# A change to a kernel

A Trainium2 kernel in Tile. Each change is traced through the code before it is run; then its result is given, and at the end why.

## The inputs

From the reference program:

~~~python
kernel_name = 'mk_cond_seq_d2_seqx_r2_d6ee20'
~~~

The reference program's inputs, by name, type and shape:

~~~text
x: float32 [4, 1024, 512]
cond_1024: float32 [4, 512]
mask_BxSxSx11_ik0: int32 [4, 1024, 1024, 11]
L0_cond_W_self: float32 [512, 1024]
L0_cond_b_self: float32 [512]
L0_cond_w_bias: float32 [11]
L0_cond_b_bias: float32 []
L0_cond_Wq: float32 [2, 512, 512]
L0_cond_bq: float32 [2, 512]
L0_cond_Wk: float32 [2, 512, 512]
L0_cond_bk: float32 [2, 512]
L0_cond_Wout: float32 [2, 16, 32, 512]
L0_cond_bout: float32 [2, 512]
L1_cond_W_mod: float32 [512, 3072]
L1_cond_b_mod: float32 [3072]
L1_cond_W_qkv: float32 [512, 3072]
L1_cond_W_out: float32 [1024, 512]
L1_cond_b_out: float32 [512]
L1_cond_W1: float32 [512, 2048]
L1_cond_b1: float32 [2048]
L1_cond_W2: float32 [2048, 512]
L1_cond_b2: float32 [512]
~~~

## The kernel

This version passes the check below. Parts that the changes do not touch are left out, as marked.

~~~python
from contextlib import ExitStack
import numpy as np
import concourse.bacc as bacc
import concourse.bass as bass
import concourse.tile as tile
from concourse import mybir
from concourse._compat import with_exitstack
from concourse.bass_utils import run_bass_kernel_spmd
from concourse.masks import make_identity
F32 = mybir.dt.float32
I32 = mybir.dt.int32
AF = mybir.ActivationFunctionType
ALU = mybir.AluOpType
AX = mybir.AxisListType
PSUM = bass.MemoryType.PSUM
P = 128
S = 1024
F = 512
FC = F // P
NT = S // P
GH, GD, NG, NL = 16, 32, 20, 11
GHC = P // GD
GCH = GH // GHC
NEG = 9000000000000000.0
H, D = 16, 64
INNER = H * D
MLP = 2048
MC = MLP // P
NGRP = 4
EPS = 1e-05
# ... lines 31 to 57 left out
):
    nc = tc.nc
    B = cond.shape[0]
    NTA = B * NT
    KV = B * NG
    def row(ap):
        return ap.unsqueeze(0)
    def evac(k, o, i):
        if k % 2 == 0:
            nc.scalar.copy(o, i)
        else:
            nc.vector.tensor_copy(o, i)
    cst = ctx.enter_context(tc.tile_pool(name="cst", bufs=1))
    ident = cst.tile([P, P], F32, name="ident")
    make_identity(nc, ident)
    eps = cst.tile([P, 1], F32, name="eps")
    nc.vector.memset(eps, EPS)
    def one_hot(k, b):
        return ident[32 * k : 32 * k + B, 32 * k + b : 32 * k + b + 1].to_broadcast([B, P])
    N_VEC = FC + 2 * FC + 2 * FC + MC + 6 * FC
    V_SELF, V_K, V_Q, V_1, V_MOD = 0, FC, 3 * FC, 5 * FC, 5 * FC + MC
    vecs = cst.tile([P, N_VEC], F32, name="vecs")
    modT = cst.tile([P, 4 * FC, B], F32, name="modT")
    SH_A, SC_A, SH_M, SC_M = 0, FC, 2 * FC, 3 * FC
    gates = cst.tile([P, F], F32, name="gates")
    mv1 = cst.tile([P, NTA, 2], F32, name="mv1")
    mv2 = cst.tile([P, NTA, 2], F32, name="mv2")
    rs1 = cst.tile([P, NTA], F32, name="rs1")
    rs2 = cst.tile([P, NTA], F32, name="rs2")
    def statistics(xt, mv, pool):
        st = pool.tile([P, 6], F32, name="st", tag="st", bufs=2)
        nc.vector.bn_stats(st, xt)
        nc.vector.bn_aggr(mv, st)
    def rstd(rs, mv, a, b):
        nc.scalar.activation(rs[:, a:b], mv[:, a:b, 1], AF.Sqrt, bias=eps)
        nc.vector.reciprocal(rs[:, a:b], rs[:, a:b])
    def spread(k, b, pg):
        nc.tensor.matmul(pg, lhsT=one_hot(k, b), rhs=gates[32 * k : 32 * k + B, :], start=True, stop=True)
        return pg
    x1d = [tc.dram_tile([P, F], F32, name=f"x1d{i}") for i in range(NTA)]
    x2d = [tc.dram_tile([P, F], F32, name=f"x2d{i}") for i in range(NTA)]
    with ExitStack() as gctx:
        KC0 = GH * 2 * NG // P
        HF = GH * NG
        gp = gctx.enter_context(tc.tile_pool(name="gp", bufs=1))
        kp = gp.tile([P, B, FC, 2 * HF], F32, name="kp")
        qbB = gp.tile([P, B, 2 * HF], F32, name="qbB")
        vb = gp.tile([P, B, KC0, P], F32, name="vb")
        qrB = gp.tile([P, B, F], F32, name="qrB")
        bsB = gp.tile([P, F], F32, name="bsB")
        wx = gp.tile([P, FC, F], F32, name="wx")
        scT = gp.tile([P, FC, 32], F32, name="scT")
        wb = gp.tile([P, NL], F32, name="wb")
        bb = gp.tile([P, 1], F32, name="bb")
        bmB = gp.tile([P, F], F32, name="bmB")
        boB = gp.tile([P, F], F32, name="boB")
        with ExitStack() as sctx:
            sp = sctx.enter_context(tc.tile_pool(name="sp", bufs=1))
            sps = sctx.enter_context(tc.tile_pool(name="sps", bufs=4, space=PSUM))
            mps = sctx.enter_context(tc.tile_pool(name="mps", bufs=2, space=PSUM))
            vcq = sp.tile([KV, 2 * F], F32, name="vcq")
            cnd = sp.tile([B, F], F32, name="cnd")
# ... lines 120 to 124 left out
            wq_in = sp.tile([P, FC, F], F32, name="wq_in")
            for t, src in ((wx, w_selfT[:F]), (wq_in, w_selfT[F:])):
                nc.sync.dma_start(t, src.rearrange("(c p) f -> p c f", p=P))
            rows = sp.tile([N_VEC, P], F32, name="rows")
# ... lines 129 to 137 left out
            for d in range(2):
                for src in (gwkT, gwq, gwoT):
                    t = sp.tile([P, FC, F], F32, name=f"w{d}", tag=f"w{len(ws)}")
                    nc.sync.dma_start(t, src[d].rearrange("(c p) f -> p c f", p=P))
                    ws.append(t)
            gboB = sp.tile([KV, 2, F], F32, name="gboB")
# ... lines 144 to 148 left out
            pv = sps.tile([P, F], F32, name="pv", tag="s")
            nc.tensor.transpose(pv[:, :N_VEC], rows, ident[:N_VEC, :N_VEC])
            nc.vector.tensor_copy(vecs, pv[:, :N_VEC])
            silu = sp.tile([B, F], F32, name="silu")
            nc.scalar.activation(silu, cnd, AF.Silu)
            condT = sp.tile([P, FC, B], F32, name="condT")
            nc.vector.memset(scT, 0.0)
            for t, src in ((condT, cnd), (scT[:, :, :B], silu)):
                pc = sps.tile([P, FC, B], F32, name="pc", tag="s")
# ... lines 158 to 160 left out
            pq = sps.tile([P, F], F32, name="pq", tag="s")
# ... lines 162 to 165 left out
            qrows = sp.tile([B, F], F32, name="qrows")
            nc.vector.tensor_copy(qrows, pq[:B])
            for b in range(B):
                pr = sps.tile([P, F], F32, name="pr", tag="s")
                nc.tensor.matmul(pr, lhsT=one_hot(0, b), rhs=qrows, start=True, stop=True)
                evac(b, qrB[:, b, :], pr)
            nz = sp.tile([KV, 1], F32, name="nz")
# ... lines 173 to 175 left out
            vcqT = sp.tile([P, 2 * FC, KV], F32, name="vcqT")
            for h in range(2):
                pt = sps.tile([P, FC, P], F32, name="pt", tag="s")
# ... lines 179 to 182 left out
            sfT = sp.tile([P, FC, KV], F32, name="sfT")
            for c in range(FC):
                pf = sps.tile([P, F], F32, name="pf", tag="s")
# ... lines 186 to 197 left out
            spr = sp.tile([KV, B, 2, GH, 2, NG], F32, name="spr")
# ... lines 199 to 205 left out
            own = sp.tile([P, KC0, GHC, GD], F32, name="own")
# ... lines 207 to 220 left out
            for d in range(2):
                wk, wq, wo = ws[3 * d : 3 * d + 3]
                pk = sps.tile([P, GCH, KV], F32, name="pk", tag="s")
# ... lines 224 to 232 left out
                po = sps.tile([P, F], F32, name="pvr", tag="s")
# ... lines 234 to 237 left out
                v = sp.tile([KV, F], F32, name="vrow", tag="vrow", bufs=2)
                nc.vector.tensor_tensor(v, po[:KV], gboB[:, d, :], ALU.add)
                vrow.append(v)
                kh = sp.tile([P, GCH, KV], F32, name="kh", tag="kh", bufs=2)
# ... lines 242 to 247 left out
                kbd = sp.tile([P, GCH, B, GHC, NG], F32, name="kbd", tag="kbd", bufs=2)
# ... lines 249 to 254 left out
                def placed(t, c):
                    return t.rearrange("p b (h d m) -> p b h d m", d=2, m=NG)[:, :, c * GHC : (c + 1) * GHC, d, :]
                for c in range(GCH):
                    flat = kbd[:, c].rearrange("p b h m -> p (b h m)")
                    for f in range(FC):
                        pw = sps.tile([P, B, GHC, NG], F32, name="pw", tag="s")
# ... lines 261 to 268 left out
                    pb = sps.tile([P, B, GHC, NG], F32, name="pb", tag="s")
# ... lines 270 to 277 left out
            for b in range(B):
                pv2 = mps.tile([P, KC0, P], F32, name="pv2", tag="m")
# ... lines 280 to 289 left out
        rp = ctx.enter_context(tc.tile_pool(name="rp", bufs=1, side="right", reuse_waits="tile"))
        qp = ctx.enter_context(tc.tile_pool(name="qp", bufs=1, side="right", reuse_waits="tile"))
        VB = 4
        xl, hT, wqk, wv, qT, kT, w1g, part = {}, {}, {}, {}, {}, {}, {}, {}
        NORM = ((x1d, mv1, rs1, SH_A, SC_A), (x2d, mv2, rs2, SH_M, SC_M))
        def norm_load(st, k):
            for i in range(k * VB, (k + 1) * VB):
                t = rp.tile([P, F], F32, name="xl", tag="xl", bufs=VB)
                nc.sync.dma_start(t, NORM[st][0][i])
                xl[st, i] = t
        def norm_row(st, i):
            _, mv, rs, _, _ = NORM[st]
            nc.vector.tensor_scalar(
                xl[st, i], xl[st, i], mv[:, i, 0:1], rs[:, i : i + 1], ALU.subtract, ALU.mult
            )
        def norm_rows(st, k):
            for i in range(k * VB, (k + 1) * VB):
                norm_row(st, i)
        def norm_T(st, k, c, bank, on_act=True):
# ... lines 309 to 312 left out
            elif c == 0:
                hT[st, k] = rp.tile([P, FC, VB * P], F32, name="hT", tag="hT", bufs=2)
# ... lines 315 to 324 left out
        def load_w(held, key, tag, src, cols):
            t = rp.tile([P, FC, 2, P], F32, name=tag, tag=tag, bufs=1 if tag == "wv" else 2)
            for k, col in enumerate(cols):
                nc.sync.dma_start(t[:, :, k, :], src[:, col : col + P].rearrange("(c p) f -> p c f", p=P))
            held[key] = t
        def load_qk(b, gp):
            load_w(wqk, (b, gp), "wqk", w_qkv, (gp * P, INNER + gp * P))
        def load_v(b, g):
            col = 2 * INNER + g * 2 * P
            load_w(wv, (b, g), "wv", w_qkv, (col, col + P))
        def load_w1(i, tag):
            load_w(w1g, i, tag, w1, (i * P, MLP // 2 + i * P))
        def mm_qk(b, gp, k, n, half, bank):
            held = (qT, kT)[k]
            if (b, gp) not in held:
                held[b, gp] = qp.tile([P, S], F32, name="qk"[k] + "T", tag="qk"[k] + "T", bufs=2)
# ... lines 341 to 357 left out
        HB = F // 2
        def sums_a(e, o, a11, a12, a21, a22):
            e.tensor_tensor(o[0], a21, a22, ALU.add)
            e.tensor_tensor(o[1], o[0], a11, ALU.subtract)
            e.tensor_tensor(a21, a11, a21, ALU.subtract)
            e.tensor_tensor(o[2], a12, o[1], ALU.subtract)
        def sums_b(e, o, b11, b12, b21, b22):
            e.tensor_tensor(o[0], b12, b11, ALU.subtract)
            e.tensor_tensor(o[1], b22, o[0], ALU.subtract)
            e.tensor_tensor(b12, b22, b12, ALU.subtract)
            e.tensor_tensor(o[2], b21, o[1], ALU.subtract)
        def seven(get, short, lhs, rhs, nk, room, done, nq=2, view=lambda t: t):
# ... lines 370 to 372 left out
            def product(t, which, fresh=False):
                for q in range(nq):
                    for k in range(nk):
                        nc.tensor.matmul(
                            t[:, q * width : (q + 1) * width],
                            lhsT=lhs(which, q, k),
                            rhs=rhs(which, q, k),
                            start=(fresh and q == 0 and k == 0),
                            stop=(k == nk - 1),
                            skip_group_check=True,
                        )
            def keep_c():
                s5.append(short())
                nc.scalar.copy(s5[0], c)
            def start_d():
                nc.vector.tensor_tensor(d, b, s5[0], ALU.add)
            def last():
                s6 = room()
                nc.vector.tensor_tensor(s6, view(b), view(s5[0]), ALU.add)
                done(1, 1, s6)
            return {
                "a": (lambda: product(a, 0, True), lambda: nc.scalar.copy(b, a)),
                "c": (lambda: product(c, 4, True), keep_c),
                "b": (lambda: product(b, 5), start_d),
                "a2": (lambda: product(a, 1), lambda: done(0, 0, a)),
                "b2": (lambda: product(b, 6), last),
                "d": (lambda: product(d, 2), lambda: done(0, 1, d)),
                "b3": (lambda: product(b, 3), lambda: done(1, 0, b)),
            }
        def with_four(**kw):
            parts = seven(**kw)
            def step(n):
                for f in parts[n]:
                    f()
            return [lambda n=n: step(n) for n in ("a", "c", "b", "a2", "b2", "d", "b3")]
        later = []
        def with_two(**kw):
            parts = seven(**kw)
            def step(names, order):
                for n in names:
                    parts[n][0]()
                later.extend(parts[n][1] for n in order)
            return [
                lambda names=names, order=order: step(names, order)
                for names, order in (("ca", "ca"), (("b", "a2"), ("a2", "b")), (("b2", "d"), ("b2", "d")), (("b3",), ("b3",)))
            ]
        ex, tx = {}, {}
        PIECE = {0: (0, 0), 1: (0, 1), 3: (1, 1), 6: (1, 0)}
        SUM_A, SUM_B = {4: 0, 5: 1, 2: 2}, {4: 0, 5: 1, 3: 2}
        def weight_sums(e, key, w, home):
            ex[key] = home()
            o = [ex[key][:, k * HB : (k + 1) * HB].rearrange("p (c f) -> p c f", c=2) for k in range(3)]
            sums_a(e, o, w[:, :2, 0, :], w[:, 2:, 0, :], w[:, :2, 1, :], w[:, 2:, 1, :])
        def of_weights(key, w, which, c):
            if which in SUM_A:
                at = SUM_A[which] * HB + c * P
                return ex[key][:, at : at + P]
            h, f = PIECE[which]
            return w[:, 2 * f + c, h, :]
        def row_sums(b):
            tx[b] = xp.tile([P, 6, F], F32, name="tx", tag="tx")
# ... lines 434 to 436 left out
            def one():
                nc.vector.tensor_tensor(o[0], b12, b11, ALU.subtract)
                nc.vector.tensor_tensor(o[1], b22, o[0], ALU.subtract)
            def two(k, e=nc.gpsimd):
                if k == 0:
                    e.tensor_tensor(b12, b22, b12, ALU.subtract)
                else:
                    e.tensor_tensor(o[2], b21, o[1], ALU.subtract)
            return one, two
        def of_rows(b, which, c):
            if which in SUM_B:
                return tx[b][:, 2 * SUM_B[which] + c, :]
            f, r = {0: (0, 0), 1: (1, 0), 2: (1, 1), 6: (0, 1)}[which]
            return hT[0, 2 * b + r][:, 2 * f + c, :]
        hs, hx = {}, {}
        def mlp_rows():
            h = hT[1, 0]
            if "mlp" not in tx:
                tx["mlp"] = xp.tile([P, 6, F], F32, name="tx", tag="tx")
            o = [tx["mlp"][:, k, :].rearrange("p (c r) -> p c r", c=2) for k in range(3)]
            sums_b(nc.gpsimd, o, h[:, :2, :HB], h[:, :2, HB:], h[:, 2:, :HB], h[:, 2:, HB:])
        def mlp_weights(e, i, home):
            weight_sums(e, i, w1g[i], home)
        def up_lhs(p):
            return lambda which, q, c: of_weights(2 * p + q, w1g[2 * p + q], which, c)
        def up_rhs(which, q, c):
            if which in SUM_B:
                return tx["mlp"][:, SUM_B[which], c * HB : (c + 1) * HB]
            f, r = {0: (0, 0), 1: (1, 0), 2: (1, 1), 6: (0, 1)}[which]
            return hT[1, 0][:, 2 * f + c, r * HB : (r + 1) * HB]
        def hidden(p, i, j):
            k = 2 * (2 * j + i)
            return hs[p][:, k : k + 2, :].rearrange("p q r -> p (q r)")
        def gelu(p, i, j, t):
            o = hidden(p, i, j)
            for q in (1, 0):
                m = i * MC // 2 + 2 * p + q
                cols = slice(q * HB, (q + 1) * HB)
                nc.scalar.activation(o[:, cols], t[:, cols], AF.Gelu, bias=vecs[:, V_1 + m : V_1 + m + 1])
        def up_sums(p):
            h = [hs[p][:, 2 * k : 2 * k + 2, :] for k in range(4)]
            sums_a(nc.vector, [hx[p][:, k] for k in range(3)], *h)
        ctx.enter_context(tc.manual_schedule())
        wp = gctx.enter_context(tc.tile_pool(name="wp", bufs=2, reuse_waits="tile"))
        ps = gctx.enter_context(tc.tile_pool(name="ps", bufs=1, space=PSUM))
        xs, adjs, xT, nzs, pfs, pas, sf, sfT2, msk, wts, att_t, softs = ({} for _ in range(12))
        def g_load(i):
            xs[i] = wp.tile([P, F], F32, name="xs", tag="xs", bufs=7)
            nc.sync.dma_start(xs[i], x[i * P : (i + 1) * P, :])
            adjs[i] = wp.tile([P, 2, NG * NL], I32, name="a", tag="a", bufs=2)
            for d in range(2):
                nc.sync.dma_start(adjs[i][:, d, :], adj[d, i * P : (i + 1) * P, :])
        def g_sum(i):
            nzs[i] = wp.tile([P, 1], F32, name="nz", tag="nz", bufs=4)
            junk = wp.tile([P, F], F32, name="junk", tag="junk", bufs=1)
            nc.scalar.activation(junk, xs[i], AF.Copy, accum_out=nzs[i])
        def opened(t):
            nc.tensor.matmul(t, lhsT=ident, rhs=wx[:, 0, : t.shape[-1]], start=True, stop=True)
        def g_start(i):
            pfs[i] = ps.tile([P, F], F32, name="pf", tag="pf", bufs=2)
            if i < 2:
                opened(pfs[i])
            nz = nzs.pop(i)
            nc.vector.tensor_scalar(nz, nz, 0.0, None, ALU.not_equal)
            nc.vector.scalar_tensor_tensor(pfs[i], qrB[:, i // NT, :], nz, bsB, ALU.mult, ALU.add)
        def g_startscores(i):
            pas[i] = ps.tile([P, 2, F], F32, name="pa", tag="pa")
            if i == 0:
                for n in range(2):
                    opened(pas[i][:, n, :])
            nc.scalar.copy(pas[i][:, :, :HF], qbB[:, i // NT, :].rearrange("p (n k) -> p n k", n=2))
        def g_xT(i):
            pt = ps.tile([P, FC, P], F32, name="pt", tag="tr")
            for c in range(FC):
                nc.tensor.transpose(pt[:, c, :], xs[i][:, c * P : (c + 1) * P], ident)
            xT[i] = wp.tile([P, FC, P], F32, name="xT", tag="xT")
            nc.scalar.copy(xT[i], pt)
        def g_self(i):
            for c in range(FC):
                nc.tensor.matmul(
                    pfs[i], lhsT=xT[i][:, c, :], rhs=wx[:, c, :], start=False, stop=(c == FC - 1),
                    skip_group_check=True,
                )
            del xT[i]
        def g_selfout(i):
            sf[i] = wp.tile([P, F], F32, name="sf", tag="sf", bufs=4)
            nc.scalar.copy(sf[i], pfs.pop(i))
        def g_selfT(i):
            pt = ps.tile([P, FC, P], F32, name="pt2", tag="tr")
            for c in range(FC):
                nc.tensor.transpose(pt[:, c, :], sf[i][:, c * P : (c + 1) * P], ident)
            sfT2[i] = wp.tile([P, FC, P], F32, name="sfT2", tag="sfT2", bufs=1)
            nc.scalar.copy(sfT2[i], pt)
        def g_mask1(i):
            af = wp.tile([P, 2 * NG, NL], F32, name="af", tag="af", bufs=1)
            nc.gpsimd.tensor_copy(af.rearrange("p m l -> p (m l)"), adjs.pop(i).rearrange("p d k -> p (d k)"))
            ab = wp.tile([P, 2 * NG, NL], F32, name="ab", tag="ab", bufs=1)
            nc.gpsimd.tensor_tensor(ab, af, wb.unsqueeze(1).to_broadcast([P, 2 * NG, NL]), ALU.mult)
            msk[i] = af, ab
        def g_mask2(i):
            af, ab = msk[i]
            on, add, mul = (wp.tile([P, 2 * NG], F32, name=n, tag=n) for n in ("on", "add", "mul"))
            nc.vector.tensor_reduce(on, af, axis=AX.X, op=ALU.add)
            nc.vector.tensor_reduce(add, ab, axis=AX.X, op=ALU.add)
            nc.vector.tensor_scalar(mul, on, 0.0, float(1.0 / np.sqrt(GD)), ALU.is_gt, ALU.mult)
            nc.vector.tensor_scalar(on, on, 0.0, -NEG, ALU.is_le, ALU.mult)
            nc.vector.scalar_tensor_tensor(add, add, bb, on, ALU.add, ALU.add)
            msk[i] = mul, add
# ... lines 545 to 557 left out
        def g_soft1(i):
            t = wp.tile([P, GH, 2 * NG], F32, name="t", tag="t", bufs=1)
            half = [P, 2, GH // 2, 2 * NG]
            nc.vector.tensor_tensor(
                t.rearrange("p (n h) k -> p n h k", n=2),
                pas.pop(i)[:, :, :HF].rearrange("p n (h k) -> p n h k", k=2 * NG),
                msk[i][0].unsqueeze(1).unsqueeze(1).to_broadcast(half),
                ALU.mult,
            )
            softs[i] = t
        def g_soft2(i):
            t = softs[i]
            nc.gpsimd.tensor_tensor(t, t, msk.pop(i)[1].unsqueeze(1).to_broadcast([P, GH, 2 * NG]), ALU.add)
        flat = [P, 2 * GH, NG]
        def g_soft3(i):
            mx = wp.tile([P, 2 * GH], F32, name="mx", tag="mx")
            tm = softs[i].rearrange("p h (d m) -> p (h d) m", d=2)
            nc.vector.tensor_reduce(mx, tm, axis=AX.X, op=ALU.max)
            nc.vector.tensor_tensor(tm, tm, mx.unsqueeze(2).to_broadcast(flat), ALU.subtract)
        def g_soft4(i):
            nc.scalar.activation(softs[i], softs[i], AF.Exp)
        def g_soft5(i):
            sm = wp.tile([P, 2 * GH], F32, name="sm2", tag="sm2")
            tm = softs.pop(i).rearrange("p h (d m) -> p (h d) m", d=2)
            nc.vector.tensor_reduce(sm, tm, axis=AX.X, op=ALU.add)
            nc.vector.reciprocal(sm, sm)
            wts[i] = wp.tile([P, 2 * GH, NG], F32, name="wts", tag="wts", bufs=1)
            nc.gpsimd.tensor_tensor(wts[i], tm, sm.unsqueeze(2).to_broadcast(flat), ALU.mult)
        def g_weightsT(i):
            att_t[i] = wp.tile([P, KC0, P], F32, name="wT", tag="wT", bufs=1)
            w = wts.pop(i).rearrange("p h m -> p (h m)")
            pt = ps.tile([P, KC0, P], F32, name="pt3", tag="wt")
            for k in range(KC0):
                nc.tensor.transpose(pt[:, k, :], w[:, k * P : (k + 1) * P], ident)
            nc.scalar.copy(att_t[i], pt)
        pos = {}
        def g_startattend(i):
            pos[i] = ps.tile([P, F], F32, name="po", tag="po")
            if i == 0:
                opened(pos[i])
            nc.scalar.copy(pos[i], sf.pop(i))
        def g_attend(i):
            for k in range(KC0):
                at = k * 3 * GD
                nc.tensor.matmul(
                    pos[i][:, at : at + P],
                    lhsT=att_t[i][:, k, :],
                    rhs=vb[:, i // NT, k, :],
                    start=False,
                    stop=(k == KC0 - 1),
                    skip_group_check=True,
                )
            del att_t[i]
        def g_rows(i):
            nc.vector.scalar_tensor_tensor(xs[i], pos.pop(i), 0.0, xs[i], ALU.max, ALU.add)
            nc.sync.dma_start(x1d[i], xs[i])
        mods = {}
        CW = F // 2
        def g_modload(r):
            kind, half = divmod(r, 2)
            if r == 2:
                for k, (at, bias) in enumerate(((2 * F, b_out), (5 * F, b2))):
                    nc.sync.dma_start(bmB[64 * k : 64 * (k + 1)], row(b_mod[at : at + F]).broadcast_to([64, F]))
                    nc.sync.dma_start(boB[64 * k + 32 : 64 * k + 64], row(bias).broadcast_to([32, F]))
            mods[r] = wp.tile([P, FC, 4, CW], F32, name="wm", tag="wm", bufs=1)
            for k, blk in enumerate(((0, 1, 3, 4), (2, 5))[kind]):
                at = blk * F + half * CW
                nc.sync.dma_start(mods[r][:, :, k, :], w_mod[:, at : at + CW].rearrange("(c p) f -> p c f", p=P))
        def g_mod(r):
            kind, half = divmod(r, 2)
            pm = ps.tile([P, F], F32, name="pm", tag="tr")
# ... lines 629 to 644 left out
            mrow = wp.tile([P, F], F32, name="mrow", tag="junk", bufs=1)
            nc.scalar.copy(mrow[:, :CW], pm[:, :CW])
            pt = ps.tile([P, 2, 4, 32], F32, name="ptm", tag="tr")
# ... lines 648 to 657 left out
        def do(f, i):
            if 0 <= i < NTA:
                f(i)
        def bank_l0(name):
            return ps.tile([P, F], F32, name=name, tag="tr")
        def bank_pf(name):
            return ps.tile([P, F], F32, name=name, tag="pf", bufs=2)
        todo = [(0, 0, k, n, half, bank_pf) for k in range(2) for n in range(2) for half in range(2)]
        def ahead(n):
            for _ in range(n):
                mm_qk(*todo.pop(0))
# ... lines 669 to 716 left out
    xp = ctx.enter_context(tc.tile_pool(name="xp", bufs=1, side="right", reuse_waits="tile"))
    vp = ctx.enter_context(tc.tile_pool(name="vp", bufs=1, side="right", reuse_waits="tile"))
    octx = ctx.enter_context(ExitStack())
    op_ = octx.enter_context(tc.tile_pool(name="op", bufs=1, side="right", reuse_waits="tile"))
    pctx = ctx.enter_context(ExitStack())
    ps = pctx.enter_context(tc.tile_pool(name="ps2", bufs=1, space=PSUM))
    with ExitStack() as actx:
        ap_ = actx.enter_context(tc.tile_pool(name="ap", bufs=1, reuse_waits="tile"))
        MM = dict(tag="mm", bufs=2)
        q1, q2 = (ps.tile([P, F], F32, name=n, tag=n) for n in ("q1", "q2"))
        two_banks = {"ma": q2, "mb": q1, "mc": q1, "md": q2}
        NP = 2 * NGRP
        GW = 2 * P
        U = 32
        KC = S // P
        QB = 256
        QT = QB // P
        NB = S // QB
        wout, gate = {}, {}
        vt, oT, xr, wn, wd, wT = {}, {}, {}, {}, {}, {}
        def bank(name):
            return ps.tile([P, F], F32, name=name, **MM)
        def load_out(b, g):
            t = op_.tile([P, 2, F], F32, name="wout", tag="wout", bufs=2)
            nc.sync.dma_start(t, w_out[g * GW : (g + 1) * GW, :].rearrange("(c p) f -> p c f", p=P))
            wout[b, g] = t
        def gate_out(b, g):
            t = wout[b, g]
            for p in range(2):
                nc.gpsimd.tensor_tensor(t[:, p, :], t[:, p, :], gate[b][0], ALU.mult)
        def load_rows(b, n):
            t = op_.tile([P, F], F32, name="xr", tag="xr", bufs=NT)
            nc.sync.dma_start(t, x1d[b * NT + n])
            xr[b, n] = t
        def gate_rows(b, n):
            nc.gpsimd.tensor_tensor(xr[b, n], xr[b, n], gate[b][1], ALU.add)
        def gates_of(b):
            got = []
            for k in range(2):
                t = op_.tile([P, F], F32, name=f"gate{k}", tag=f"gate{k}")
                nc.scalar.copy(t, spread(k, b, bank("pg")))
                got.append(t)
            gate[b] = got
        def short():
            return op_.tile([P, F], F32, name="s", tag="s", bufs=2)
        def home_ex():
            return xp.tile([P, 3 * HB], F32, name="ex", tag="ex", bufs=2)
        def qk_sums(b, gp):
            weight_sums(nc.gpsimd, ("qk", b, gp), wqk[b, gp], home_ex)
        def v_sums(b, g):
            weight_sums(nc.gpsimd, ("v", b, g), wv[b, g], home_ex)
        def keys_of(t):
            return t.rearrange("p (m k c) -> p m k c", c=4, k=32)
        def keys_at(b, gp, j):
            return kT[b, gp].rearrange("p (c m k) -> p m k c", c=4, m=NT)[:, 4 * j : 4 * j + 4]
        def qk_steps(b, gp):
            def room():
                return keys_at(b, gp, 1)
            def done(i, j, t):
                for k, held in enumerate((qT, kT)):
                    if (b, gp) not in held:
                        held[b, gp] = qp.tile([P, S], F32, name="qk"[k] + "T", tag="qk"[k] + "T", bufs=2)
                if i == 0:
                    nc.scalar.mul(qT[b, gp][:, j * F : (j + 1) * F], t, float(D**-0.5))
                elif j == 0:
                    nc.scalar.copy(keys_at(b, gp, 0), keys_of(t))
# ... lines 783 to 787 left out
        def v_steps(b, g):
            def at(i, j):
                if (b, g) not in vt:
                    vt[b, g] = vp.tile([P, NT, GW], F32, name="v", tag="v", bufs=2)
                return vt[b, g][:, VB * j : VB * (j + 1), i * P : (i + 1) * P]
            def rows_of(t):
                return t.rearrange("p (n f) -> p n f", n=VB)
            def done(i, j, t):
                if (i, j) != (1, 1):
                    nc.scalar.copy(at(i, j), rows_of(t))
# ... lines 798 to 802 left out
        def attend(b, gp, k):
            po = ps.tile([P, QB], F32, name="pav", **MM)
# ... lines 805 to 815 left out
            if k == 0:
                oT[b, gp] = op_.tile([P, S], F32, name="oT", tag="oT", bufs=3)
# ... lines 818 to 821 left out
        def project(b, g, n):
            po = ps.tile([P, F], F32, name="pout", **MM)
# ... lines 824 to 837 left out
        def scores(b, gp, t):
            sc = [ps.tile([P, S], F32, name="psc", tag="sc", bufs=2) for _ in range(2)]
# ... lines 840 to 850 left out
        def largest(sc):
            mx = ap_.tile([P, 1], F32, name="mx", tag="mx", bufs=4)
            nc.vector.tensor_reduce(mx, sc, axis=AX.X, op=ALU.max, negate=True)
            return mx
        def weights(sc, mx):
            w = ap_.tile([P, S], F32, name="w", tag="w", bufs=4)
            sm = ap_.tile([P, 1], F32, name="sm", tag="sm", bufs=4)
            nc.scalar.activation(w, sc, AF.Exp, bias=mx, accum_out=sm)
            return w, sm
        def scaled(j, w, sm):
            nc.vector.reciprocal(sm, sm)
            if j == 0:
                nc.scalar.mul(w, w, sm)
            else:
                nc.gpsimd.tensor_scalar(w, w, sm, None, ALU.mult)
        def turn(b, gp, t, j):
            k, at = divmod(t, QT)
            if at == 0:
                wd[j] = ap_.tile([P, 4 * KC, QT, U], F32, name="wd", tag=f"wd{j}", bufs=1 + j)
                if j == 0:
                    wT[b, gp, k] = ap_.tile([P, 2, 4, KC, QT * U], F32, name="wT", tag="wT", bufs=2)
            nc.vector.transpose(wd[j][:, :, at, :], wn.pop((b, gp, t, j)).rearrange("p (m k) -> p m k", k=U))
            if at == QT - 1:
                flat = wd[j].rearrange("p m t q -> p (m t q)")
                for u in range(4):
                    nc.sync.dma_start(
                        wT[b, gp, k][:, j, u].rearrange("p m q -> p (m q)"), flat[U * u : U * (u + 1), :]
                    )
        def home_q(tag):
            return lambda: qp.tile([P, S], F32, name="ex", tag=tag, bufs=2)
        def home_v():
            return vp.tile([P, NT, GW], F32, name="hs", tag="v", bufs=2)
        def halves():
            two = [ps.tile([P, S], F32, name="up", tag="sc", bufs=2) for _ in range(2)]
            return {n: two[k // 2][:, k % 2 * F : (k % 2 + 1) * F] for k, n in enumerate(("ma", "mb", "mc", "md"))}
        fill = []
        NS = B * NP * NT
        LAG = 4
        chain = []
        def add(lo, hi, units, place, f, *args):
            fill.append((lo, hi, units, place, lambda: f(*args)))
        def add_steps(lo, hi, units, steps):
            for k, f in enumerate(steps):
                chain.append(len(fill))
                add(lo + k, hi + k, units * (1 if k == 3 else 2), 2, f)
        ORDER = (
            ("qk", 0, -5, -5, -11, -8), ("v", 0, -1, 0, -12, -6), ("qk", 1, 2, 3, -5, -2),
            ("qk", 2, 8, 11, 2, 5), ("v", 1, 9, 16, 4, 6), ("qk", 3, 16, 19, 10, 13),
            ("qk", 4, 24, 27, 18, 21), ("v", 2, 25, 31, 20, 22), ("qk", 5, 32, 35, 26, 29),
            ("qk", 6, 40, 43, 34, 37), ("v", 3, 40, 47, 35, 38), ("qk", 7, 48, 48, 42, 45),
        )
        for b in range(B):
            s0 = b * NP * NT
            for kind, n, lo, hi, ld, sm in ORDER:
                if b == 0 and lo < 8:
                    if (kind, n) == ("qk", 0):
                        continue
                    lo, hi, sm = (0, 0, -1) if kind == "v" else (4, 4, 1)
                units, load, sums, steps = (
                    (1, load_qk, qk_sums, qk_steps) if kind == "qk" else (1.05, load_v, v_sums, v_steps)
                )
                if b > 0 or lo >= 8:
                    add(s0 + ld, s0 + ld, 0, 0, load, b, n)
                add(s0 + sm, s0 + sm, 0, 4, sums, b, n)
                add_steps(s0 + lo, s0 + hi, units, steps(b, n))
            for gp in range(NP):
                g, p = divmod(gp, 2)
                at = s0 + gp * NT
                if gp == 0 and b > 0:
                    for h, (ld, rws, tr) in enumerate(
                        ((-16, (-15, -14, -14, -13), -12), (-10, (-9, -9, -8, -8), -7))
                    ):
                        add(at + ld, at + ld, 0, 0, norm_load, 0, 2 * b + h)
                        for n, rw in enumerate(rws):
                            add(at + rw, at + rw, 0, 4, norm_row, 0, (2 * b + h) * VB + n)
# ... lines 926 to 931 left out
                for k in range(NB):
                    lo = at + QT * k + LAG
                    add(lo, lo + (lo < NS - 8), 2, 1, attend, b, gp, k)
                if p == 1:
                    for n in range(NT):
                        lo = at + QT * (NB - 1) + LAG + (3 if g == 0 else 2)
                        add(lo, lo + 7, 1, 2, project, b, g, n)
                if gp == 0:
                    lo = max(at - 3, 0)
                    add(lo, lo, 0.5, 2, gates_of, b)
                    for n in range(NT):
                        lo = at + (1 + n if b == 0 else 13 + n // 2)
                        add(lo, lo, 0, 0, load_rows, b, n)
                        add(lo + 1, lo + 1, 0, 4, gate_rows, b, n)
                if p == 0:
                    add(at + 8, at + 8, 0, 0, load_out, b, g)
                    add(at + 9, at + 9, 0, 4, gate_out, b, g)
        add(3, 3, 0, 4, rstd, rs1, mv1, NT, NTA)
        add(NS - 20, NS - 20, 0, 4, rstd, rs2, mv2, 0, 3 * NT)
        add(NS - 16, NS - 16, 0, 0, norm_load, 1, 0)
        for n in range(VB):
            add(NS - 15 + n, NS - 15 + n, 0, 4, norm_row, 1, n)
        for c in range(FC):
            add(NS - 11 + c // 2, NS - 11 + c // 2, 0.4, 3, norm_T, 1, 0, c, bank)
        def put_w1(i, t):
            w1g[i] = t
            for k in range(2):
                col = k * MLP // 2 + i * P
                nc.sync.dma_start(t[:, :, k, :], w1[:, col : col + P].rearrange("(c p) f -> p c f", p=P))
        def put_w1_rows():
            t = rp.tile([P, FC, VB * P], F32, name="w1h", tag="hT", bufs=2)
            for k in range(2):
                put_w1(3 + k, t[:, :, k * HB : (k + 1) * HB].rearrange("p c (k f) -> p c k f", k=2))
        for i in range(3):
            add(NS - 12 + i, NS - 12 + i, 0, 0, load_w1, i, "wqk" if i < 2 else "wv")
        add(NS - 7, NS - 7, 0, 0, put_w1_rows)
        add(NS - 8, NS - 8, 0, 4, mlp_rows)
        for i in range(4):
            at = NS - (10, 9, 6, 5)[i]
            add(at, at, 0, 4, mlp_weights, nc.gpsimd, i, home_ex if i < 2 else home_q("qk"[i - 2] + "T"))
        def room0():
            hs[0] = hs.get(0) or home_v()
            return hidden(0, 1, 1)
        def done0(i, j, t):
            hs[0] = hs.get(0) or home_v()
            if (i, j) != (1, 1):
                nc.scalar.copy(hidden(0, i, j), t)
# ... lines 979 to 982 left out
        where = [f[0] for f in fill]
        inside = set(chain)
        def load_of(ks):
            used = {}
            for k in ks:
                used[where[k]] = used.get(where[k], 0) + fill[k][2]
            return used
        def order_chain():
            used = load_of(k for k in range(len(fill)) if k not in inside)
            best = {0: (0, ())}
            for s in range(-8, NS):
                new = {}
                for n, (cost, at) in best.items():
                    load = used.get(s, 0)
                    for m in range(2):
                        if m > 0:
                            if n + m > len(chain) or not fill[chain[n + m - 1]][0] <= s <= fill[chain[n + m - 1]][1]:
                                break
                            load += fill[chain[n + m - 1]][2]
                        if n + m < len(chain) and fill[chain[n + m]][1] <= s:
                            continue
                        c = cost + load * load
                        if n + m not in new or c < new[n + m][0]:
                            new[n + m] = c, (at, (s,) * m)
                best = new
            at = best[len(chain)][1]
            slots = []
            while at:
                at, part_ = at
                slots.append(part_)
            for k, s in zip(chain, [s for part_ in reversed(slots) for s in part_]):
                where[k] = s
        def order_others():
            used = load_of(range(len(fill)))
            moved = True
            while moved:
                moved = False
                for k, (lo, hi, units, _, _) in enumerate(fill):
                    if k in inside:
                        continue
                    to = min(range(lo, hi + 1), key=lambda s: used.get(s, 0) - (units if s == where[k] else 0))
                    if used.get(to, 0) + units < used[where[k]] - 1e-9:
                        used[where[k]] -= units
                        used[to] = used.get(to, 0) + units
                        where[k] = to
                        moved = True
        for _ in range(4):
            order_chain()
            order_others()
        kinds = {}
        for k, f in enumerate(fill):
            if k not in inside:
                kinds.setdefault((f[0], f[1], f[2], f[3]), []).append(k)
        for ks in kinds.values():
            for k, w in zip(ks, sorted(where[k] for k in ks)):
                where[k] = w
        def emit(a, b):
            for s in range(a, b):
                for _, k in sorted((f[3], k) for k, f in enumerate(fill) if where[k] == s):
                    fill[k][4]()
        first_sums, more_sums = row_sums(0)
# ... lines 1044 to 1047 left out
        before = None
        for s in range(NS + 1):
# ... lines 1050 to 1064 left out
            if s < NS:
# ... lines 1066 to 1068 left out
                before = now
            if s < NS:
                emit(s, s + 1)
        sc_banks = halves()
        late = []
        second = with_four(
            get=sc_banks.get, short=short, lhs=up_lhs(1), rhs=up_rhs, nk=2, room=short,
            done=lambda i, j, t: late.append((i, j, t)),
        )
        for k in (0, 3):
            second[k]()
        for i in (5, 6):
            t = home_q("qk"[i - 5] + "T")()
            put_w1(i, t.rearrange("p (c k f) -> p c k f", c=FC, k=2))
        for i in range(2):
            for j in range(2):
                gelu(0, i, j, hidden(0, i, j))
        emit(NS, NS + 2)
        for k in (1, 2, 4, 5, 6):
            second[k]()
        emit(NS + 2, NS + 4)
        hs[1] = home_v()
        for i, j, t in late:
            gelu(1, i, j, t)
    with ExitStack() as mctx:
        mp = mctx.enter_context(tc.tile_pool(name="mp", bufs=1, reuse_waits="tile"))
        hs[2] = mp.tile([P, NT, HB], F32, name="hs2")
        hs[3] = mp.tile([P, NT, HB], F32, name="hs3")
        put_w1(7, mp.tile([P, FC, 2, P], F32, name="w1_7"))
        for i in range(4, MC // 2):
            mlp_weights(nc.vector, i, lambda: mp.tile([P, 3 * HB], F32, name="ex", tag="ex", bufs=4))
        emit(NS + 4, NS + 24)
        octx.close()
        pctx.close()
        mp2 = mctx.enter_context(tc.tile_pool(name="mp2", bufs=1, reuse_waits="tile"))
        ps = mctx.enter_context(tc.tile_pool(name="ps3", bufs=1, space=PSUM))
        w2s = [mp2.tile([P, 4, F], F32, name=f"w2_{k}") for k in range(4)]
        for k in (0, 2, 1, 3):
            nc.sync.dma_start(w2s[k], w2[k * F : (k + 1) * F, :].rearrange("(c p) f -> p c f", p=P))
        w2x = [mp2.tile([P, 3, 4, HB], F32, name=f"w2x{k}") for k in range(2)]
        for p in range(4):
            hx[p] = mp2.tile([P, 3, 2, HB], F32, name=f"hx{p}")
        up_banks, dn_banks = (
            {n: ps.tile([P, F], F32, name=n + x) for n in ("ma", "mb", "mc", "md")} for x in "ud"
# ... lines 1113 to 1116 left out
        gate2, bias2 = (tx["mlp"][:, k, :] for k in (3, 4))
        def dn_lhs(which, t, c):
            p, q = divmod(c, 2)
            rows = slice(t * P, (t + 1) * P)
            at = {4: 0, 5: 1, 2: 2}.get(which)
            if at is not None:
                return hx[p][:, at, q, rows]
            return hs[p][:, 2 * {0: 0, 1: 1, 6: 2, 3: 3}[which] + q, rows]
        def dn_rhs(which, t, c):
            k, r = divmod(c, 4)
            at = {4: 0, 5: 1, 3: 2}.get(which)
            if at is not None:
                return w2x[k][:, at, r, :]
            h, f = {0: (0, 0), 1: (1, 0), 2: (1, 1), 6: (0, 1)}[which]
            return w2s[2 * h + k][:, r, f * HB : (f + 1) * HB]
        def new_bank(name):
            flip.append(0)
            return up_banks[("ma", "mc")[len(flip) % 2]]
        def short():
            return mp2.tile([P, F], F32, name="s", tag="s", bufs=3)
        flip = []
        rows2 = {}
        NB2 = NTA // VB
        for k in range(NB2):
            b = k * VB // NT
            nxt = k + 1
            if nxt < NB2:
# ... lines 1144 to 1161 left out
            def between():
# ... lines 1163 to 1170 left out
                for n in range(VB):
                    i = k * VB + n
                    rows2[n] = rp.tile([P, F], F32, name="x2", tag="xl", bufs=VB)
# ... lines 1174 to 1176 left out
                for n in range(VB):
                    nc.gpsimd.tensor_tensor(rows2[n], rows2[n], bias2, ALU.add)
            def dn_done(i, j, t):
                y = t if (i, j) == (1, 1) else short()
                g = gate2[:, j * HB : (j + 1) * HB].unsqueeze(1).to_broadcast([P, 2, HB])
                nc.vector.tensor_tensor(
                    y.rearrange("p (t f) -> p t f", t=2), t.rearrange("p (t f) -> p t f", t=2), g, ALU.mult
                )
                for n in range(2):
                    o = rows2[2 * i + n][:, j * HB : (j + 1) * HB]
                    nc.vector.tensor_tensor(o, o, y[:, n * HB : (n + 1) * HB], ALU.add)
                    if (i, j) in ((0, 1), (1, 0)):
                        at = k * VB + 2 * i + n
                        nc.sync.dma_start(out[at * P : (at + 1) * P, :], rows2[2 * i + n])
            steps = with_four(
                get=dn_banks.get, short=short, lhs=dn_lhs, rhs=dn_rhs, nk=MC // 2, room=short, done=dn_done
# ... lines 1193 to 1203 left out
):
# ... lines 1205 to 1234 left out
    for name, a in ins.items():
        a = np.ascontiguousarray(a)
        arrays[f"in_{name}"] = a
        args.append(nc.dram_tensor(f"in_{name}", a.shape, mybir.dt.from_np(a.dtype), kind="ExternalInput").ap())
    args.append(nc.dram_tensor("out_0", (nb * s, f), F32, kind="ExternalOutput").ap())
# ... lines 1240 to 1244 left out
~~~

## The check

Each version is built for the chip and then run in the instruction-level simulator with its race detector on. The run must end, and the outputs must be finite and agree with the reference within bounds. A version can fail by a data race, a semaphore race, a deadlock, NaN or inf, wrong values, a read of memory that it has not written, or a refusal by the build. The simulator fills memory that was never written with NaN and refuses most reads of bytes that still belong to an earlier tile. Tile gives a tile its slot at its first write; tiles of one tag take their slots in the order in which the code first writes them, while other ready work may be reordered; a deadlock over slots is found when the kernel is built.

## Change 1, to the kernel above

~~~diff
--- before.py
+++ after.py
@@ -387,7 +387,7 @@
             def start_d():
                 nc.vector.tensor_tensor(d, b, s5[0], ALU.add)
             def last():
-                s6 = room()
+                s6 = room() if room else s5[0]
                 nc.vector.tensor_tensor(s6, view(b), view(s5[0]), ALU.add)
                 done(1, 1, s6)
             return {
@@ -737,7 +737,7 @@
         def bank(name):
             return ps.tile([P, F], F32, name=name, **MM)
         def load_out(b, g):
-            t = op_.tile([P, 2, F], F32, name="wout", tag="wout", bufs=2)
+            t = op_.tile([P, 2, F], F32, name="wout", tag="wout", bufs=1)
             nc.sync.dma_start(t, w_out[g * GW : (g + 1) * GW, :].rearrange("(c p) f -> p c f", p=P))
             wout[b, g] = t
         def gate_out(b, g):
@@ -758,9 +758,9 @@
                 got.append(t)
             gate[b] = got
         def short():
-            return op_.tile([P, F], F32, name="s", tag="s", bufs=2)
+            return op_.tile([P, F], F32, name="s", tag="s", bufs=1)
         def home_ex():
-            return xp.tile([P, 3 * HB], F32, name="ex", tag="ex", bufs=2)
+            return xp.tile([P, 3 * HB], F32, name="ex", tag="ex", bufs=1)
         def qk_sums(b, gp):
             weight_sums(nc.gpsimd, ("qk", b, gp), wqk[b, gp], home_ex)
         def v_sums(b, g):
@@ -866,7 +866,7 @@
         def turn(b, gp, t, j):
             k, at = divmod(t, QT)
             if at == 0:
-                wd[j] = ap_.tile([P, 4 * KC, QT, U], F32, name="wd", tag=f"wd{j}", bufs=1 + j)
+                wd[j] = ap_.tile([P, 4 * KC, QT, U], F32, name="wd", tag=f"wd{j}", bufs=2)
                 if j == 0:
                     wT[b, gp, k] = ap_.tile([P, 2, 4, KC, QT * U], F32, name="wT", tag="wT", bufs=2)
             nc.vector.transpose(wd[j][:, :, at, :], wn.pop((b, gp, t, j)).rearrange("p (m k) -> p m k", k=U))
@@ -894,25 +894,32 @@
                 chain.append(len(fill))
                 add(lo + k, hi + k, units * (1 if k == 3 else 2), 2, f)
         ORDER = (
-            ("qk", 0, -5, -5, -11, -8), ("v", 0, -1, 0, -12, -6), ("qk", 1, 2, 3, -5, -2),
-            ("qk", 2, 8, 11, 2, 5), ("v", 1, 9, 16, 4, 6), ("qk", 3, 16, 19, 10, 13),
-            ("qk", 4, 24, 27, 18, 21), ("v", 2, 25, 31, 20, 22), ("qk", 5, 32, 35, 26, 29),
-            ("qk", 6, 40, 43, 34, 37), ("v", 3, 40, 47, 35, 38), ("qk", 7, 48, 48, 42, 45),
+            ("qk", 0, -5, -5), ("v", 0, -1, 0), ("qk", 1, 2, 3), ("qk", 2, 8, 11), ("v", 1, 9, 16), ("qk", 3, 16, 19),
+            ("qk", 4, 24, 27), ("v", 2, 25, 31), ("qk", 5, 32, 35), ("qk", 6, 40, 43), ("v", 3, 40, 47), ("qk", 7, 48, 48),
         )
+        ends = {"qk": [None, None], "v": []}
+        behind = []
         for b in range(B):
             s0 = b * NP * NT
-            for kind, n, lo, hi, ld, sm in ORDER:
+            for kind, n, lo, hi in ORDER:
                 if b == 0 and lo < 8:
                     if (kind, n) == ("qk", 0):
+                        ends[kind] = ends[kind][1:]
                         continue
-                    lo, hi, sm = (0, 0, -1) if kind == "v" else (4, 4, 1)
+                    lo, hi = (0, 0) if kind == "v" else (4, 4)
                 units, load, sums, steps = (
                     (1, load_qk, qk_sums, qk_steps) if kind == "qk" else (1.05, load_v, v_sums, v_steps)
                 )
                 if b > 0 or lo >= 8:
-                    add(s0 + ld, s0 + ld, 0, 0, load, b, n)
-                add(s0 + sm, s0 + sm, 0, 4, sums, b, n)
+                    old = ends[kind].pop(0)
+                    if old is not None:
+                        behind.append((len(fill), old, 1))
+                    add(-1, -1, 0, 0, load, b, n)
+                if chain:
+                    behind.append((len(fill), chain[-2], 0))
+                add(-1, -1, 0, 4, sums, b, n)
                 add_steps(s0 + lo, s0 + hi, units, steps(b, n))
+                ends[kind].append(chain[-1])
             for gp in range(NP):
                 g, p = divmod(gp, 2)
                 at = s0 + gp * NT
@@ -937,15 +944,15 @@
                         lo = at + QT * (NB - 1) + LAG + (3 if g == 0 else 2)
                         add(lo, lo + 7, 1, 2, project, b, g, n)
                 if gp == 0:
-                    lo = max(at - 3, 0)
+                    lo = max(at - 1, 0)
                     add(lo, lo, 0.5, 2, gates_of, b)
                     for n in range(NT):
-                        lo = at + (1 + n if b == 0 else 13 + n // 2)
+                        lo = at + (1 + n if b == 0 else 14 + n // 2)
                         add(lo, lo, 0, 0, load_rows, b, n)
                         add(lo + 1, lo + 1, 0, 4, gate_rows, b, n)
                 if p == 0:
-                    add(at + 8, at + 8, 0, 0, load_out, b, g)
-                    add(at + 9, at + 9, 0, 4, gate_out, b, g)
+                    add(at + 13, at + 13, 0, 0, load_out, b, g)
+                    add(at + 14, at + 14, 0, 4, gate_out, b, g)
         add(3, 3, 0, 4, rstd, rs1, mv1, NT, NTA)
         add(NS - 20, NS - 20, 0, 4, rstd, rs2, mv2, 0, 3 * NT)
         add(NS - 16, NS - 16, 0, 0, norm_load, 1, 0)
@@ -966,9 +973,9 @@
             add(NS - 12 + i, NS - 12 + i, 0, 0, load_w1, i, "wqk" if i < 2 else "wv")
         add(NS - 7, NS - 7, 0, 0, put_w1_rows)
         add(NS - 8, NS - 8, 0, 4, mlp_rows)
-        for i in range(4):
-            at = NS - (10, 9, 6, 5)[i]
-            add(at, at, 0, 4, mlp_weights, nc.gpsimd, i, home_ex if i < 2 else home_q("qk"[i - 2] + "T"))
+        for i in range(3):
+            at = NS - (10, 9, 6)[i]
+            add(at, at, 0, 4, mlp_weights, nc.gpsimd, i, home_q("qk"[i - 1] + "T") if i > 0 else home_ex)
         def room0():
             hs[0] = hs.get(0) or home_v()
             return hidden(0, 1, 1)
@@ -1029,9 +1036,11 @@
         for _ in range(4):
             order_chain()
             order_others()
+        for k, n, late in behind:
+            where[k] = where[n] + late
         kinds = {}
         for k, f in enumerate(fill):
-            if k not in inside:
+            if k not in inside and k not in {k for k, _, _ in behind}:
                 kinds.setdefault((f[0], f[1], f[2], f[3]), []).append(k)
         for ks in kinds.values():
             for k, w in zip(ks, sorted(where[k] for k in ks)):
@@ -1072,14 +1081,14 @@
         sc_banks = halves()
         late = []
         second = with_four(
-            get=sc_banks.get, short=short, lhs=up_lhs(1), rhs=up_rhs, nk=2, room=short,
+            get=sc_banks.get, short=short, lhs=up_lhs(1), rhs=up_rhs, nk=2,
+            room=None,
             done=lambda i, j, t: late.append((i, j, t)),
         )
         for k in (0, 3):
             second[k]()
-        for i in (5, 6):
-            t = home_q("qk"[i - 5] + "T")()
-            put_w1(i, t.rearrange("p (c k f) -> p c k f", c=FC, k=2))
+        put_w1(5, home_q("qT")().rearrange("p (c k f) -> p c k f", c=FC, k=2))
+        mlp_weights(nc.vector, 3, home_q("kT"))
         for i in range(2):
             for j in range(2):
                 gelu(0, i, j, hidden(0, i, j))
@@ -1094,7 +1103,8 @@
         mp = mctx.enter_context(tc.tile_pool(name="mp", bufs=1, reuse_waits="tile"))
         hs[2] = mp.tile([P, NT, HB], F32, name="hs2")
         hs[3] = mp.tile([P, NT, HB], F32, name="hs3")
-        put_w1(7, mp.tile([P, FC, 2, P], F32, name="w1_7"))
+        for i in (6, 7):
+            put_w1(i, mp.tile([P, FC, 2, P], F32, name=f"w1_{i}"))
         for i in range(4, MC // 2):
             mlp_weights(nc.vector, i, lambda: mp.tile([P, 3 * HB], F32, name="ex", tag="ex", bufs=4))
         emit(NS + 4, NS + 24)
@@ -1133,7 +1143,7 @@
             flip.append(0)
             return up_banks[("ma", "mc")[len(flip) % 2]]
         def short():
-            return mp2.tile([P, F], F32, name="s", tag="s", bufs=3)
+            return mp2.tile([P, F], F32, name="s", tag="s", bufs=2)
         flip = []
         rows2 = {}
         NB2 = NTA // VB
@@ -1189,7 +1199,7 @@
                         at = k * VB + 2 * i + n
                         nc.sync.dma_start(out[at * P : (at + 1) * P, :], rows2[2 * i + n])
             steps = with_four(
-                get=dn_banks.get, short=short, lhs=dn_lhs, rhs=dn_rhs, nk=MC // 2, room=short, done=dn_done
+                get=dn_banks.get, short=short, lhs=dn_lhs, rhs=dn_rhs, nk=MC // 2, room=None, done=dn_done
             )
             for n, f in enumerate(steps):
                 f()
~~~

### Trace

1. Hunks in order.
 - `last`: `s6 = room() if room else s5[0]`, so with no room the sum overwrites the kept tile.
 - `load_out` tag wout 2 to 1; `short` in `op_` tag s 2 to 1; `home_ex` tag ex 2 to 1.
 - `turn`: tag wd0 1 to 2 (wd1 already had 2).
 - `ORDER` loses load and sum slots; `ends` and `behind` derive them from chain positions.
 - `gates_of` moves from at-3 to at-1; later-batch `load_rows` from at+13 to at+14; `load_out`/`gate_out` to at+13/at+14.
 - `mlp_weights` in the fill: i=0 in ex, i=1 in a qT slot at NS-9, i=2 in a kT slot at NS-6; i=3 leaves the fill.
 - `behind` is applied after the ordering, and those entries are kept out of `kinds`.
 - `second`: room None; afterwards only w1 block 5 goes to qT, and sums of block 3 go to kT on the vector engine.
 - Block 6 gets a tile in `mp`. `mp2` tag s 3 to 2, down product room None.

2. In-place sum: does anything read the old s5 after `last`? Order "a","c","b","a2","b2","d","b3": c writes s5, b reads it in `start_d`, b2 reads it in `last`. Nothing later names s5 except through `done(1, 1, s6)`. The add has one PSUM input and one SBUF input, with output exactly equal to its SBUF input, elementwise. `view` in both None callers is the identity. The in-place add is sound.

3. Tag s with one slot in `op_`: can two be live? Printed callers of `short` are `keep_c`, and formerly `room=short` in `second`. qk uses `keys_at(b, gp, 1)`; p=0 has `room0`, which returns `hidden(0, 1, 1)`. v's room is left out, but its `done` skips the copy for (1,1), which fits a result already in place. In `second`, s5 lives until the `late` gelus. Chain steps all lie below NS (`order_chain` ranges to NS), and p=0's gelus on `hidden(0, i, j)` come before `second[1]`, so no later printed request competes. One slot suffices.

4. `mp2` tag s with two slots. Down product: s5; y00 at a2 (second slot), freed after its two adds; `last` needs no new tile; d's y01 and b3's y10 come after s5 and y00 are finished with. Peak is two. The up products of the last phase are left out, so their use of s is unseen.

5. wout with one slot. `project` for g: lo = s0+16g+8+6+4+2 = s0+16g+20 (21 for g=0), hi = lo+7, so at most s0+28 for g=0. The next `load_out` is at s0+16+13 = s0+29. For g=3: projects 68..75, and the next batch's load is at 64+13 = 77. First use for g=1 is slot 36, gated at 30. The load always follows the last reader, so no waiting cycle over the slot arises.

6. gates: tag gate0/gate1 has one slot. The last `gate_out` of a batch is at s0+48+14 = 62; the next `gates_of` is at 63. At the old at-3 = 61 the new tile would have come before that reader; the move closes it. For b=0, `gates_of` stays at 0, with the first `gate_rows` at 2. xr: next-batch loads at 78..81, after project's 75; `gate_rows` 79..82, before the first project at 85.

7. Are `behind` indices right? `add_steps` appends four entries, so `chain[-1]` is b3 and `chain[-2]` is the (b2, d) step. `len(fill)` is taken just before each `add`, so it indexes the new load or sums. `where` is read after four orderings, and chain entries are not touched by the `kinds` pass. Entries with lo=hi=-1 and units 0 cannot move in `order_others`. The loop variable `late` is an int until `late = []` resets it.

8. ex with one slot: which products read it? `SUM_A` is {4, 5, 2}: c, b, d. The last, d, is issued in the third step by `parts[n][0]()`, at place 2; the new sums are in the same slot at place 4. b3 (which 3) reads w only. The next product's c is at least two slots later, since the chain takes at most one step per slot. First trips: v0 sums at -1, steps 0..3; qk1 sums at 2, steps from 4; qk2 sums at 6, steps from 8. Middle: next batch's qk0 sums at 48+2 = 50, steps from 59; v0 sums at 61, steps from 63. Tail: qk7's d at NS-14, w1 block 0's sums at NS-10. Writer and readers alternate correctly.

9. Weight loads against tags. wqk has two slots: with `ends` [None] after skipping qk0 and [None, qk1] after qk1, qk2 pops None and loads at -1; qk3 pops qk1's end (7), loading at 8. v1 pops v0's end (3), loading at 4, and its sums wait for qk2's third step at 10 or later. Could a sum come before its load? qk(n) loads one slot after qk(n-2) ends, and the preceding product's third step is later than that. v products always have qk products between them. Closed. For qk2 at -1, qk0's eight `todo` pieces must be done; they use `bank_pf` of a pool entered on `gctx`, and the lines that drain them are left out. Slot -1 was already emitted for v0's sums.

10. qT at NS-9: who holds it? gp 6 scores take slots NS-16..NS-9. The printed `emit(s, s + 1)` stands at the loop bottom, after that slot's attention work, so the t=7 read of qT(b,6) should precede the write; `scores` itself is left out. A [P, S] tile holds 768 columns. kT at NS-6 takes gp 6's old slot. Block 1's ex is ready before `mlp_rows` at NS-8.

11. Block 3 sums late on the vector engine: does `second[0]` or `second[3]` need them? Those are which 0 and 1, from `PIECE` (0,0) and (0,1). `sums_a` rewrites only a21, which is which 6. c comes after the sums. The kT slot is that of gp 7, whose scores are already issued; ex2 keeps the other. Block 5 takes a qT slot, gp 7's.

12. Block 6 is written into `mp` before `mlp_weights` 4..7 read it, and tag ex there has four slots for four tiles.

13. Space per partition: wd is 32·2·32·4 = 8192 bytes more. Saved on the right: wout 4096, s 2048, ex 3072, total 9216. Net 1024 bytes less. Last phase: w1_6 +4096, minus s 2048 and ex 3072, net 1024 less. Before `mp2`, `mp` (36 KiB) replaces `ap_`, whose w, wd and wT alone take 80 KiB. It fits.

14. Weighing: no step reached a fault. The riskiest new access is the single ex slot refilled behind the d product; `behind.append((len(fill), chain[-2], 0))` with place 4 after place 2 closes it. What is left uncertain is in the left-out parts: v's room, last-phase up products, and the draining of qk0. The forecast is a pass.

Verdict before the run: it passes the check (chance of passing: 86 in 100).

### Result

The version passed the check. It also gave the right result on a Trainium2 chip.

## Why change 1 passed

A near version deadlocked:

~~~text
DeadlockException: Deadlock detected!
Tile gate0_6544 (needed by I-6547, InstTensorCopy from kernel.py::757) is waiting for a slot of tag 'gate0' (without tag= or offset=, a tile's tag is its name) of pool 'op' (bufs=1); all of that tag's slots are held by gate0_3599.
Tile pav_6589 (needed by I-6590, InstMatmult from kernel.py::809) is waiting for a slot of tag 'mm' of pool 'ps2' (bufs=2); all of that tag's slots are held by pg_6545, pg_6549.
If the tiles on a line above must be live at the same time, raise bufs= for their tag or give some of them another tag.
  line 1250, in kernel: with tile.TileContext(nc) as tc:
~~~

From that version to this one:

~~~diff
--- before.py
+++ after.py
@@ -388,5 +388,5 @@
                 nc.vector.tensor_tensor(d, b, s5[0], ALU.add)
             def last():
-                s6 = room()
+                s6 = room() if room else s5[0]
                 nc.vector.tensor_tensor(s6, view(b), view(s5[0]), ALU.add)
                 done(1, 1, s6)
@@ -945,13 +945,13 @@
                         add(lo, lo + 7, 1, 2, project, b, g, n)
                 if gp == 0:
-                    lo = max(at - 3, 0)
+                    lo = max(at - 1, 0)
                     add(lo, lo, 0.5, 2, gates_of, b)
                     for n in range(NT):
-                        lo = at + (1 + n if b == 0 else 13 + n // 2)
+                        lo = at + (1 + n if b == 0 else 14 + n // 2)
                         add(lo, lo, 0, 0, load_rows, b, n)
                         add(lo + 1, lo + 1, 0, 4, gate_rows, b, n)
                 if p == 0:
-                    add(at + 16, at + 16, 0, 0, load_out, b, g)
-                    add(at + 17, at + 17, 0, 4, gate_out, b, g)
+                    add(at + 13, at + 13, 0, 0, load_out, b, g)
+                    add(at + 14, at + 14, 0, 4, gate_out, b, g)
         add(3, 3, 0, 4, rstd, rs1, mv1, NT, NTA)
         add(NS - 20, NS - 20, 0, 4, rstd, rs2, mv2, 0, 3 * NT)
@@ -1083,5 +1083,5 @@
         second = with_four(
             get=sc_banks.get, short=short, lhs=up_lhs(1), rhs=up_rhs, nk=2,
-            room=lambda: rp.tile([P, F], F32, name="s6", tag="xl", bufs=VB),
+            room=None,
             done=lambda i, j, t: late.append((i, j, t)),
         )
@@ -1200,5 +1200,5 @@
                         nc.sync.dma_start(out[at * P : (at + 1) * P, :], rows2[2 * i + n])
             steps = with_four(
-                get=dn_banks.get, short=short, lhs=dn_lhs, rhs=dn_rhs, nk=MC // 2, room=short, done=dn_done
+                get=dn_banks.get, short=short, lhs=dn_lhs, rhs=dn_rhs, nk=MC // 2, room=None, done=dn_done
             )
             for n, f in enumerate(steps):
~~~

The easiest place to break was the single slot of tags `gate0` and `gate1`. With B above 1, `gates_of` of the next batch takes new tiles there, while `gate_out(b, g)` still reads `gate[b][0]` of the old batch.

The last such reader is g=3, gp=6, at = s0+48. Here `add(at + 14, at + 14, 0, 4, gate_out, b, g)` puts it in slot s0+62, and `lo = max(at - 1, 0)` puts the next `gates_of` in s0+63.

The near version had `gate_out` at s0+48+17 = s0+65 and `gates_of` at s0+64-3 = s0+61, so the new tile was requested four slots before its predecessor's last reader. Its message fits this: gate0_6544 waits, the slot is held by gate0_3599. The copies cannot empty pg_6545 and pg_6549, which hold both `mm` slots, so pav_6589 waits too. The rest of the cycle is likely: `gate_out` sits on Pool behind work that needs the blocked scalar and tensor queues.

Neither move alone restores the order: 65 is after 63, and 62 is after 61. The old passing kernel had `at + 9`, slot 57, before 61. The message names the waiting tile and the holder; the deciding rule, that a slot returns only when its holder's readers are done, is how Tile releases a tile, and the slot numbers come from the code.

The trace in hindsight. The forecast was right. Step 6 decided it: it put the last `gate_out` at 62 and the next `gates_of` at 63, and saw that 61 would precede that reader, the order behind the near version's deadlock. Step 14 ranked the `ex` slot as riskiest instead; its closing line also holds.

The recounted slots of steps 5, 6, 8 and 9 and the bytes of step 13 agree with the code.

Steps 3 (v's room, p=0's steps), 4 (up products), 9 (draining of qk0) and 10 (`scores`) rested in part on left-out lines. The pass, and the right result on a chip, settle those doubts for this version.

To carry over. When a change moves the loads or readers of a single-slot tile in a hand-placed schedule, compute the slot of the old tile's last reader and of the next tile's first write at the batch boundary, and check that the reader comes first. If the blocked write also holds PSUM slots, follow who else waits for them.
